# Four message-passing steps of a graph network, with edge and node updates

A Trainium2 kernel in raw Bass, and a series of changes to it. Each change is traced through the code, then its result is given.

After setup, `tables0` builds two row tables (`p_table`, `q_table`) from the node features, `I1` builds the edge state and one-hot masks, and four steps follow, each an edge part and then a node part. The edge part goes through groups of 512 edges in pairs of buffers: SP and Pool load, PE multiplies into PSUM, ACT and DVE finish each group, and DVE adds window sums into `agg`. The node part goes through five chunks of 640 nodes, updates `xc`, and in all but the last step rewrites the two tables. Within a part, named semaphores with running counts order the engines. Between parts every engine waits on `phase`, which SP alone increments, and a flag computed from the destination indices selects an extra general path.

## The inputs

The reference program's inputs, by name, type and shape:

~~~text
x: float32 [3125, 128]
src: int32 [50000]
dst: int32 [50000]
edge_attr_4: float32 [50000, 4]
L0_gnn_enc_W: float32 [4, 128]
L0_gnn_enc_b: float32 [128]
L0_gnn_eW1: float32 [384, 256]
L0_gnn_eb1: float32 [256]
L0_gnn_eW2: float32 [256, 128]
L0_gnn_eb2: float32 [128]
L0_gnn_eg: float32 [128]
L0_gnn_ebeta: float32 [128]
L0_gnn_nW1: float32 [256, 256]
L0_gnn_nb1: float32 [256]
L0_gnn_nW2: float32 [256, 128]
L0_gnn_nb2: float32 [128]
L0_gnn_ng: float32 [128]
L0_gnn_nbeta: float32 [128]
~~~

## The kernel

This version passes the check below. Parts that the changes do not touch are left out, as marked.

~~~python
from contextlib import ExitStack
import concourse.bass as bass
from concourse import mybir
F32, F16, F8, I32 = mybir.dt.float32, mybir.dt.float16, mybir.dt.float8e4, mybir.dt.int32
ALU = mybir.AluOpType
ACT = mybir.ActivationFunctionType
AX = mybir.AxisListType
ds = bass.ds
P = 128
N, E = 3125, 50000
D, H, RAW, STEPS, EPS = 128, 256, 4, 4, 1e-5
TPG = 4
GE = TPG * P
G1 = -(-E // GE)
NT = -(-N // P)
NPAD = NT * P
G2 = (E + NT * (GE - 1)) // GE
G2 += G2 % 2
BIG = float(1 << 20)
LAST = E - (G1 - 1) * GE
CH = 5
NCH = NT // CH
CW = CH * P
EP, EC = 125, 400
RSQRT_SEED = float(0x5F3759DF)
FIRST = 3
NEWTON = 3
NEWTON_OPS = 2 + 3 * NEWTON
def build_program(nc, x_in, src_in, dst_in, attr_in, enc_W, enc_b, eW1, eb1, eW2, eb2, eg, ebeta,
                  nW1, nb1, nW2, nb2, ng, nbeta, out):
    ctx = ExitStack()
    with ctx:
        def sb(name, shape, dt):
            return ctx.enter_context(nc.sbuf_tensor(name, shape, dt))
        def sem(name):
            return ctx.enter_context(nc.semaphore(name))
        def dram(name, shape, dt):
            return nc.dram_tensor(name, shape, dt, kind="Internal").ap()
# ... lines 39 to 53 left out
        win = sb("win", [1, P], I32)
        flag = sb("flag", [1, 1], I32)
        w1_hi = sb("w1_hi", [P, H], F16)
        w1_lo = sb("w1_lo", [P, H], F16)
# ... lines 58 to 81 left out
        def take(words, dt=F32):
            a = cut[0]
            cut[0] += words
            assert cut[0] <= 13000, cut[0]
            v = arena[:, a:a + words]
            return v if dt == F32 else v.bitcast(dt)
        h32 = [take(2 * GE).rearrange("p (k e) -> p k e", k=2) for _ in range(2)]
        hh = [take(GE, F16).rearrange("p (k e) -> p k e", k=2) for _ in range(2)]
# ... lines 90 to 140 left out
        def gtake(words, dt=F32):
            a = gcut[0]
            gcut[0] += words
            assert gcut[0] <= 15616
            v = gp[:, a:a + words]
            return v if dt == F32 else v.bitcast(dt)
        g_rec = gtake(EC * 8, I32).rearrange("p (e w) -> p e w", w=8)
        g_dst = gtake(EC, I32)
        g_src = gtake(EC, I32)
        g_attr = gtake(EC * RAW, I32).rearrange("p (e w) -> p e w", w=RAW)
        g_q = gtake(EC)
        g_mask = gtake(EC)
        g_scan = gtake(EC)
        g_acc = gtake(EC)
        g_pos = gtake(EC, I32)
        g_ones = gtake(EC)
        g_cnt = gtake(NT)
        g_tot = gtake(NT)
# ... lines 159 to 167 left out
        psum = ctx.enter_context(nc.psum_tensor("psum", [P, 8, 512], F32))
        def ps_h(k):
            return psum[:, 2 * k:2 * k + 2, :]
        def ps_v(k):
            return psum[:, 4 + k, :]
        ps_t = psum[:, 6, :].bitcast(F16)
        ps_a = psum[:, 7, :]
        class Sems:
            def __init__(self, prefix):
                self.prefix, self.made = prefix, {}
            def __call__(self, name):
                if name not in self.made:
                    self.made[name] = sem(f"{self.prefix}_{name}")
                return self.made[name]
        SU = Sems("setup")
        GS = Sems("general")
        Z = Sems("init")
        E1, E2 = Sems("edge"), Sems("edge2")
        ND = Sems("node")
        phase = sem("phase")
        block = ctx.enter_context(nc.Block())
        def fence(eng):
            eng.wait_ge(SU("flag"), 1)
        def newton(dve, v, y, tmp, chain, base):
            n = [0]
            def done(i):
                i.then_inc(chain, 1)
                n[0] += 1
                dve.wait_ge(chain, base + n[0])
            done(dve.tensor_scalar(v, v, 1.0 / D, EPS, ALU.mult, ALU.add))
            done(dve.tensor_scalar(y.bitcast(I32), v.bitcast(I32), -0.5, RSQRT_SEED, ALU.mult, ALU.add))
            for _ in range(NEWTON):
                done(dve.tensor_tensor(tmp, y, y, ALU.mult))
                done(dve.scalar_tensor_tensor(tmp, tmp, -0.5, v, ALU.mult, ALU.mult))
                done(dve.scalar_tensor_tensor(y, tmp, 1.5, y, ALU.add, ALU.mult))
            assert n[0] == NEWTON_OPS
        def setup_sp(sp):
            def load(dst, src, name="w"):
                sp.dma_start(dst, src).then_inc(SU(name), 16)
# ... lines 207 to 232 left out
            sp.wait_ge(SU("xrows"), 32)
            sp.wait_ge(SU("flag"), 1)
            with sp.If(sp.value_load(flag[0:1, 0:1], min_val=0, max_val=1) > 0):
                general_sp(sp)
            with sp.Else():
                na = E * RAW
                sp.dma_start(attr_p[0:E, :].rearrange("e w -> (e w)").rearrange("(a b) -> a b", a=100),
# ... lines 240 to 247 left out
            sp.wait_ge(SU("weights"), 1)
            sp.sem_inc(phase, 1)
        NW = 16 * (15 + 2 * TPG)
        def general_sp(sp):
# ... lines 252 to 259 left out
            sp.wait_ge(GS("filled"), 16 * len(range(0, G2 * GE // 8, P)))
            sp.sem_inc(GS("ready"), 1)
            sp.wait_ge(GS("sorted"), 1)
            sp.dma_start(g_all, records.rearrange("(g e) w -> g e w", e=GE)).then_inc(GS("back"), 16)
# ... lines 264 to 266 left out
        def setup_pool(pool):
# ... lines 268 to 277 left out
            pool.affine_select(out=ident32[:, :], in_=ident32[:, :], compare_op=ALU.not_equal, fill=1.0,
                               base=0, pattern=[[-1, P]], channel_multiplier=1).then_inc(SU("ident"), 1)
            pool.wait_ge(SU("flag"), 1)
            with pool.If(pool.value_load(flag[0:1, 0:1], min_val=0, max_val=1) > 0):
                general_pool(pool)
            with pool.Else():
                pool.nop()
        def general_pool(pool):
            pool.memset(g_tri[:, :], 1.0).then_inc(GS("tri"), 1)
            pool.wait_ge(GS("tri"), 1)
            pool.affine_select(out=g_tri[:, :], in_=g_tri[:, :], compare_op=ALU.is_ge, fill=0.0,
                               base=-1, pattern=[[1, P]], channel_multiplier=-1).then_inc(GS("tri"), 1)
            pool.wait_ge(GS("pos"), 1)
            pool.wait_ge(GS("ready"), 1)
            with pool.Fori(0, EC // 2) as j:
                for k in range(2):
                    pool.wait_ge(GS(f"put{k}"), 16 * j)
                    pool.tensor_copy(g_stage[k], g_rec[:, ds(2 * j + k, 1), :].rearrange("p a w -> p (a w)")).then_inc(GS("staged"), 1)
                    pool.tensor_copy(g_spos[k], g_pos[:, ds(2 * j + k, 1)]).then_inc(GS("staged"), 1)
                    pool.wait_ge(GS("staged"), 4 * j + 2 * k + 2)
                    pool.indirect_dma_start(out=records, out_offset=bass.IndirectOffsetOnAxis(ap=g_spos[k][0:EP, :], axis=0),
                                            in_=g_stage[k][0:EP, :], in_offset=None).then_inc(GS(f"put{k}"), 16)
            for k in range(2):
                pool.wait_ge(GS(f"put{k}"), 16 * (EC // 2))
            pool.sem_inc(GS("sorted"), 1)
        def setup_dve(dve):
            chain = SU("dve")
            n = [0]
            def done(i):
                i.then_inc(chain, 1)
                n[0] += 1
                dve.wait_ge(chain, n[0])
            done(dve.memset(red, 0.0))
# ... lines 311 to 322 left out
            done(dve.tensor_scalar(red[:, 0:1], red[:, 0:1], float(N - P), None, ALU.min))
            done(dve.tensor_reduce(red[0:G1, 1:2], d_grp[0:G1, 0:LAST], AX.X, ALU.max))
            done(dve.tensor_reduce(red[0:G1 - 1, 2:3], d_grp[0:G1 - 1, LAST:GE], AX.X, ALU.max))
            done(dve.tensor_tensor(red[0:G1, 1:2], red[0:G1, 1:2], red[0:G1, 2:3], ALU.max))
            done(dve.tensor_tensor(red[0:G1, 3:4], red[0:G1, 1:2], red[0:G1, 0:1], ALU.subtract))
            dve.sem_inc(SU("width"), 1)
            dve.wait_ge(SU("widthT"), 1)
            done(dve.tensor_reduce(red[0:1, 4:5], psum[0:1, 0, 0:G1], AX.X, ALU.max))
            dve.tensor_scalar(flag[0:1, 0:1], red[0:1, 4:5], float(P - 1), None, ALU.is_gt).then_inc(SU("flag"), 1)
            dve.wait_ge(SU("flag"), 1)
            dve.wait_ge(SU("w"), NW)
            done(dve.tensor_copy(w1_hi[:, :], tmpw[:, 0:H]))
            done(dve.tensor_tensor(w1_lo[:, :], tmpw[:, 0:H], w1_hi[:, :], ALU.subtract))
            w2 = tmpv[:, 0:2 * D].rearrange("p (k f) -> p k f", k=2)
            def centre(w, cols):
                done(dve.tensor_reduce(cols, w, AX.X, ALU.add))
                done(dve.tensor_scalar(cols, cols, -1.0 / D, None, ALU.mult))
# ... lines 340 to 358 left out
            pair_p_bias(done, dve)
            dve.sem_inc(SU("weights"), 1)
            with dve.If(dve.value_load(flag[0:1, 0:1], min_val=0, max_val=1) > 0):
                general_dve(dve)
            with dve.Else():
                dve.nop()
            c2 = SU("dve2")
            m = [0]
            def done2(i):
                i.then_inc(c2, 1)
                m[0] += 1
                dve.wait_ge(c2, m[0])
# ... lines 371 to 376 left out
            dve.tensor_copy(rel16.rearrange("g (t p) -> g t p", t=TPG),
                            d_grp.rearrange("g (p t) -> g t p", t=TPG)).then_inc(SU("rel"), 1)
            dve.sem_inc(SU("grp"), 1)
            dve.wait_ge(SU("relT"), 1)
            dve.tensor_copy(rel_all[:, :, 0:G2], psum[:, 2, :].rearrange("p (t g) -> p t g", t=TPG)[:, :, 0:G2]).then_inc(SU("cols"), 1)
# ... lines 382 to 387 left out
        def pair_p_bias(done, dve):
            done(dve.tensor_copy(p_bias[0:1, :], p_bias32[:, :]))
            done(dve.tensor_tensor(d_row[:, :], p_bias32[:, :], p_bias[0:1, :], ALU.subtract))
            done(dve.tensor_copy(p_bias[32:33, :], d_row[:, :]))
        def general_dve(dve):
            c = GS("dve")
            n = [0]
            def done(i):
                i.then_inc(c, 1)
                n[0] += 1
                dve.wait_ge(c, n[0])
# ... lines 399 to 411 left out
            for b in range(NT):
                done(dve.tensor_scalar(g_mask[0:EP, :], g_q[0:EP, :], float(b), None, ALU.is_equal))
                done(dve.tensor_tensor_scan(g_scan[0:EP, :], g_ones[0:EP, :], g_mask[0:EP, :], 0.0, ALU.mult, ALU.add))
                done(dve.tensor_copy(g_cnt[0:EP, b:b + 1], g_scan[0:EP, EC - 1:EC]))
                done(dve.tensor_tensor(g_scan[0:EP, :], g_scan[0:EP, :], g_mask[0:EP, :], ALU.mult))
                done(dve.tensor_tensor(g_acc[0:EP, :], g_acc[0:EP, :], g_scan[0:EP, :], ALU.add))
            dve.sem_inc(GS("counts"), 1)
            dve.wait_ge(GS("sums"), 1)
            done(dve.tensor_scalar(g_tot[0:EP, :], psum[0:EP, 1, 0:NT], float(GE - 1), None, ALU.add))
# ... lines 421 to 434 left out
        def setup_pe(pe):
# ... lines 436 to 439 left out
            pe.matmul(psum[0:1, 1, 0:H], beta_col[:, :], tmpw[:, 0:H], start=True, stop=True).then_inc(SU("betaw"), 1)
            pe.wait_ge(SU("flag"), 1)
            with pe.If(pe.value_load(flag[0:1, 0:1], min_val=0, max_val=1) > 0):
                pe.wait_ge(GS("counts"), 1)
                pe.wait_ge(GS("tri"), 2)
                pe.matmul(psum[:, 0, 0:NT], g_tri[0:EP, :], g_cnt[0:EP, :], start=True, stop=True)
                pe.matmul(psum[0:EP, 1, 0:NT], g_ones[0:EP, 0:EP], g_cnt[0:EP, :], start=True, stop=True).then_inc(GS("sums"), 1)
            with pe.Else():
                pe.nop()
            pe.wait_ge(SU("grp"), 1)
# ... lines 450 to 456 left out
        class Init:
            def __init__(self, S, first, last):
                self.S, self.first, self.last = S, first // 2, last // 2
            def loop(self, eng, body):
                with eng.Fori(self.first, self.last) as q:
                    for k in range(2):
                        body(eng, q, k)
            def sp(self, sp):
                S = self.S
                def load(q, k):
                    g = 2 * q + k
                    sp.wait_ge(S("atT"), 2 * q)
                    fence(sp)
                    sp.dma_start(at_in[k][:, 0:TPG * RAW],
                                 attr_p.rearrange("(g p t) w -> g p (t w)", p=P, t=TPG)[ds(g, 1), :, :].rearrange("a p w -> (a p) w")).then_inc(S(f"at{k}"), 16)
                    sp.wait_ge(S("oht"), 2 * q)
                    fence(sp)
                    sp.dma_start(rel_b[k], rel_rows[ds(g, 1), :].rearrange("a e -> (a e)").partition_broadcast(P)).then_inc(S(f"rb{k}"), 16)
                def store(q, k):
                    g = 2 * q + k
                    sp.wait_ge(S("oht"), 2 * q + k + 1)
                    sp.wait_ge(S("oh"), 2 * q + k + 1)
                    fence(sp)
                    for m01, here in ((onehot, oh0), (onehot_t, oht0)):
                        sp.dma_start(m01[ds(g, 1), :, :].rearrange("a p c -> (a p) c"), here[k].bitcast(F32)).then_inc(S(f"oh{k}"), 16)
                    sp.wait_ge(S("lo"), 2 * q + k + 1)
                    fence(sp)
                    sp.dma_start(state[ds(g, 1), :, :].rearrange("a p c -> (a p) c"), st0[k].rearrange("p t c -> p (t c)")).then_inc(S(f"st{k}"), 16)
                for k in range(2):
                    load(self.first, k)
                with sp.Fori(self.first + 1, self.last) as q:
                    for k in range(2):
                        load(q, k)
# ... lines 490 to 497 left out
            def pe(self, pe):
                S = self.S
                def body(pe, q, k):
                    m = 2 * q + k
                    pe.wait_ge(S(f"at{k}"), 16 * q + 16)
                    pe.wait_ge(S("atc"), m - k)
                    pe.transpose(psum[0:TPG * RAW + 1, k, 0:P], at_in[k], ident32[:, :]).then_inc(S("atT"), 1)
                    pe.wait_ge(S("atc"), m + 1)
                    pe.wait_ge(S("enc"), m - k)
                    pe.matmul(psum[:, 2 + k, :], atT[k][0:TPG * RAW + 1, :], enc_bd[:, :, :].rearrange("a t f -> a (t f)"),
                              start=True, stop=True).then_inc(S("encm"), 1)
                    pe.wait_ge(S("oh"), m + 1)
                    pe.wait_ge(S("deg"), m - k)
                    fence(pe)
                    for t in range(TPG):
                        i = pe.matmul(psum[:, 4 + k, 0:P], ones16[:, :], oh0[k][:, t * P:(t + 1) * P],
                                      start=t == 0, stop=t == TPG - 1)
                    i.then_inc(S("degm"), 1)
                pe.wait_ge(S("one"), 2)
                self.loop(pe, body)
            def act(self, act):
                S = self.S
# ... lines 520 to 531 left out
            def dve(self, dve):
                S = self.S
                def body(dve, q, k):
# ... lines 535 to 538 left out
                    dve.wait_ge(S("rel"), m + 1)
                    fence(dve)
                    for t in range(TPG):
                        i = dve.tensor_scalar(oh0[k][:, t * P:(t + 1) * P], node_iota[:, :], rel_now[k][:, t:t + 1],
                                              None, ALU.is_equal, saturate=False)
                    i.then_inc(S("oh"), 1)
                    dve.wait_ge(S(f"rb{k}"), 16 * q + 16)
                    fence(dve)
                    dve.tensor_scalar(oht0[k], rel_b[k], part_iota[:, :], None,
                                      ALU.is_equal, saturate=False).then_inc(S("oht"), 1)
# ... lines 549 to 561 left out
        class Edge:
            def __init__(self, S, g0, n):
                self.S, self.g0, self.n = S, g0, n
                assert n % 2 == 0
            def loop(self, eng, body, pairs):
                first, last = FIRST, self.n // 2
                for i in range(first):
                    body(i)
                with eng.Fori(first, last) as i:
                    body(i)
                for i in range(last, pairs):
                    body(i)
            def has(self, m, lo=0):
                return not isinstance(m, int) or lo <= m < self.n
# ... lines 576 to 590 left out
                def store(m, k):
                    sp.wait_ge(S("el"), c(m) + 1)
                    fence(sp)
                    sp.dma_start(state[ds(m + self.g0, 1), :, :].rearrange("a p c -> (a p) c"),
                                 st_out[k].rearrange("p t c -> p (t c)")).then_inc(S(f"out{k}"), 16)
                def load_sum(m, k):
                    if self.has(m - 2):
                        sp.wait_ge(S("sum"), c(m) - 1)
                        fence(sp)
                    sp.dma_start(oh[k].bitcast(F32), onehot[ds(m + self.g0, 1), :, :].rearrange("a p c -> (a p) c")).then_inc(S(f"oh{k}"), 16)
                load(0, 0)
                load(1, 1)
                def body(i):
                    for k in range(2):
                        if self.has(2 * i + 2 + k):
                            load(2 * i + 2 + k, k)
                        if self.has(2 * i - 2 + k):
                            load_sum(2 * i - 2 + k, k)
                            store(2 * i - 2 + k, k)
# ... lines 610 to 620 left out
            def pool(self, pool, s):
                S, n = self.S, self.n
                c = lambda m: s * n + m
                def body(i):
                    for k in range(2):
                        m = 2 * i + k
                        if self.has(m - 2):
                            pool.wait_ge(S("src"), c(m) - 1)
                            fence(pool)
                        pool.tensor_copy(idx_now[k], idx_all[:, ds(m + self.g0, 1), :].rearrange("p a t -> p (a t)")).then_inc(S("idx"), 1)
                        pool.wait_ge(S("idx"), c(m) + 1)
                        fence(pool)
                        for t in range(TPG):
                            pool.indirect_dma_start(
# ... lines 635 to 637 left out
                for i in range(2):
                    body(i)
                with pool.Fori(2, n // 2) as i:
                    body(i)
            def pe(self, pe, s):
# ... lines 643 to 645 left out
                def A(m, k, i):
                    if not self.has(m):
                        return
                    pe.wait_ge(S(f"st{k}"), 16 * cp(i) + 16)
                    if self.has(m - 1):
# ... lines 651 to 656 left out
                def B(m, k, i):
                    if not self.has(m):
                        return
                    pe.wait_ge(S(f"q{k}"), 32 * cp(i) + 32)
                    if self.has(m - 2):
                        pe.wait_ge(S("hh"), c(m) - 1)
                    fence(pe)
                    for half in range(2):
                        for p in range(2):
# ... lines 666 to 682 left out
                def C(m, k):
                    if not self.has(m):
                        return
                    if self.has(m - 2):
                        pe.wait_ge(S("scaled"), c(m) - 1)
                    pe.matmul(ps_v(k), ones16[0:64, :], v_bias[:, :], start=True, stop=False, skip_group_check=True)
                    pe.wait_ge(S("hl"), c(m) + 1)
                    for t in range(TPG):
                        for half in range(2):
                            for h, w in ((hh, w2_hi), (hh, w2_lo), (hl, w2_hi)):
                                x = pe.matmul(ps_v(k)[:, t * P:(t + 1) * P], h[k][:, half, t * P:(t + 1) * P], w[:, half, :],
                                              start=False, stop=half == 1 and h is hl, skip_group_check=True)
                    x.then_inc(S("v"), 1)
                def Dm(m, k, i):
                    if not self.has(m):
                        return
                    pe.wait_ge(S("el"), c(m) + 1)
                    if self.has(m - 1):
                        pe.wait_ge(S("added"), c(m))
                    pe.wait_ge(S(f"oh{k}"), 16 * cp(i) + 16)
                    fence(pe)
                    for t in range(TPG):
                        for p in range(2):
                            x = pe.matmul(ps_a[:, 0:P], st_out[k][:, t, p * D:(p + 1) * D], oh[k][:, t * P:(t + 1) * P],
                                          start=t == 0 and p == 0, stop=t == TPG - 1 and p == 1, skip_group_check=True)
                    x.then_inc(S("sum"), 1)
                A(0, 0, 0)
# ... lines 710 to 719 left out
                for i in range(first):
                    body(i)
                with pe.Fori(first, last) as i:
                    body(i)
                for i in range(last, n // 2 + 2):
                    body(i)
            def act(self, act, s):
                S, n = self.S, self.n
                c = lambda m: s * n + m
                def silu32(m, k):
                    if self.has(m):
                        act.wait_ge(S("h"), c(m) + 1)
                        if self.has(m - 2):
                            act.wait_ge(S("hl"), c(m) - 1)
                        act.activation(h32[k], ps_h(k), ACT.Silu).then_inc(S("h32"), 1)
                def silu16(m, k):
                    if self.has(m):
                        if self.has(m - 2):
                            act.wait_ge(S("v"), c(m) - 1)
                        act.activation(hh[k], ps_h(k), ACT.Silu).then_inc(S("hh"), 1)
                def evac(m, k):
                    if self.has(m):
                        act.wait_ge(S("transposed"), c(m) + 1)
                        if self.has(m - 2):
                            act.wait_ge(S("h"), c(m) - 1)
                        act.copy(eT[k].rearrange("p k e -> p (k e)"), ps_t[:, :]).then_inc(S("eT"), 1)
                def square(m, k):
                    if self.has(m):
                        act.wait_ge(S("v"), c(m) + 1)
                        if self.has(m - 1):
                            act.wait_ge(S("ssq"), c(m))
                        act.activation(sq, ps_v(k), ACT.Square).then_inc(S("sq"), 1)
                def cast(m, k):
                    if self.has(m):
                        act.wait_ge(S("new"), c(m) + 1)
                        if self.has(m - 2):
                            act.wait_ge(S("sum"), c(m) - 1)
                            act.wait_ge(S(f"out{k}"), 16 * (s * (n // 2) + i_of(m, k)))
                        act.copy(st_out[k][:, :, 0:D], e_new[k].rearrange("p (t f) -> p t f", t=TPG)).then_inc(S("eh"), 1)
                def i_of(m, k):
                    return m // 2 if isinstance(m, int) else cast_i[0]
                cast_i = [0]
                evac(0, 0)
# ... lines 763 to 775 left out
                for i in range(first):
                    body(i)
                with act.Fori(first, last) as i:
                    body(i)
                for i in range(last, n // 2 + 1):
                    body(i)
            def dve(self, dve, s):
# ... lines 783 to 786 left out
                def low(m, k):
                    if self.has(m):
                        dve.wait_ge(S("h32"), c(m) + 1)
                        dve.wait_ge(S("hh"), c(m) + 1)
                        if self.has(m - 2):
                            dve.wait_ge(S("v"), c(m) - 1)
                        dve.tensor_tensor(hl[k], h32[k], hh[k], ALU.subtract).then_inc(S("hl"), 1)
                def sums(m, k):
                    if self.has(m):
                        dve.wait_ge(S("sq"), c(m) + 1)
                        dve.tensor_reduce(nv[:, 4 * k:4 * k + 4], sq.rearrange("p (t f) -> p t f", t=TPG), AX.X, ALU.add).then_inc(S("ssq"), 1)
# ... lines 798 to 805 left out
                def add_new(m, k):
                    if self.has(m):
                        dve.wait_ge(S("scaled"), c(m) + 1)
                        dve.wait_ge(S("resid"), c(m) + 1)
                        dve.tensor_tensor(e_new[k], e_new[k], resid[k], ALU.add).then_inc(S("new"), 1)
                def residual(m, k, i):
                    if self.has(m):
                        dve.wait_ge(S(f"st{k}"), 16 * cp(i) + 16)
                        if self.has(m - 2):
                            dve.wait_ge(S("new"), c(m) - 1)
                        dve.tensor_tensor(resid[k].rearrange("p (t f) -> p t f", t=TPG), st_in[k][:, :, 0:D],
                                          st_in[k][:, :, D:2 * D], ALU.add).then_inc(S("resid"), 1)
                def low_new(m, k):
                    if self.has(m):
                        dve.wait_ge(S("eh"), c(m) + 1)
                        dve.tensor_tensor(st_out[k][:, :, D:2 * D], e_new[k].rearrange("p (t f) -> p t f", t=TPG),
                                          st_out[k][:, :, 0:D], ALU.subtract).then_inc(S("el"), 1)
                def add_window(m, k):
                    if self.has(m):
                        dve.wait_ge(S("sum"), c(m) + 1)
                        if self.has(m - 1):
                            dve.wait_ge(S("added"), c(m))
                        fence(dve)
                        w = dve.value_load(win[0:1, ds(m + self.g0, 1)], min_val=0, max_val=N - P)
                        dve.tensor_tensor(agg[:, ds(w, P)], agg[:, ds(w, P)], ps_a[:, 0:P], ALU.add).then_inc(S("added"), 1)
# ... lines 831 to 852 left out
        HW_ = CW // 2
        def ps_n(hf, m):
            return psum[:, 2 * hf + m, 0:HW_]
        def ps_u(t):
            return psum[:, 4 + t // 4, (t % 4) * P:(t % 4) * P + P]
        def ps_x(t):
            return psum[:, t % 2, 0:P]
        def ps_p(t):
            return psum[:, 6 + t % 2, :]
        def rows_of(ap, c):
            return ap[ds(c * CW, CW), :].rearrange("(t p) f -> p t f", p=P)
        class Node:
            def __init__(self, S, update, tables, final):
                self.S, self.update, self.tables, self.final = S, update, tables, final
                self.before = NCH if update else 0
            def sp(self, sp, s):
                S = self.S
                with sp.Fori(0, NCH) as c:
                    a = s * NCH + c
                    b = a + self.before
                    if self.update:
                        sp.wait_ge(S("hid"), 2 * a)
                        fence(sp)
                        sp.dma_start(xTc, x_cols[:, ds(c * CW, CW)]).then_inc(S("ldT"), 16)
                    sp.wait_ge(S("xT") if self.tables else S("fin"), CH * b if self.tables else c)
                    sp.wait_ge(S("xst"), 16 * b)
                    fence(sp)
                    sp.dma_start(xc, rows_of(x_rows, c)).then_inc(S("ld"), 16)
                    if self.final:
                        sp.dma_start(x0c[:, 0:CH, :], rows_of(x0_rows, c)).then_inc(S("ld0"), 16)
                        sp.wait_ge(S("fin"), c + 1)
                        fence(sp)
                        sp.dma_start(rows_of(out_pad, c), xc).then_inc(S("xst"), 16)
                    elif self.update:
                        sp.wait_ge(S("xn"), a + 1)
                        fence(sp)
                        sp.dma_start(rows_of(x_rows, c), xc).then_inc(S("xst"), 16)
                    else:
                        sp.sem_inc(S("xst"), 16)
                    if self.tables:
                        for t in range(CH):
                            sp.wait_ge(S("plo"), CH * b + t + 1)
                            fence(sp)
                            for k, table in ((0, p_table), (1, q_table)):
                                sp.dma_start(table[ds(c * CW + t * P, P), :].rearrange("n (s e) -> n s e", s=2),
                                             pq[t % 2][:, :, k, :]).then_inc(S(f"tab{t % 2}"), 16)
                        sp.wait_ge(S("xT"), CH * b + CH)
                        fence(sp)
                        sp.dma_start(x_cols[:, ds(c * CW, CW)], xTn).then_inc(S("xTst"), 16)
                e = s * NCH + NCH + self.before
                sp.wait_ge(S("xst"), 16 * e)
                if self.tables:
                    sp.wait_ge(S("xTst"), 16 * e)
                    sp.wait_ge(S("tab0"), 32 * 3 * e)
                    sp.wait_ge(S("tab1"), 32 * 2 * e)
                fence(sp)
            def pe(self, pe, s):
                S = self.S
                with pe.Fori(0, NCH) as c:
                    a = s * NCH + c
                    b = a + self.before
                    if self.update:
                        pe.wait_ge(S("ldT"), 16 * a + 16)
                        for hf in range(2):
                            pe.wait_ge(S("act1"), 2 * a)
                            fence(pe)
                            for m in range(2):
                                for k in range(2):
                                    rhs = agg[:, ds(c * CW + hf * HW_, HW_)] if k else xTc[:, hf * HW_:(hf + 1) * HW_]
                                    x = pe.matmul(ps_n(hf, m), nw1[:, k, m * P:(m + 1) * P], rhs, start=k == 0, stop=k == 1)
                            x.then_inc(S("hid"), 1)
                        pe.wait_ge(S("xn"), a)
                        for t in range(CH):
                            pe.wait_ge(S("act1"), 2 * a + (1 if t < 2 else 2))
                            pe.matmul(ps_u(t), ones16[0:64, :], u_bias[:, :], start=True, stop=False, skip_group_check=True)
                            for k in range(2):
                                x = pe.matmul(ps_u(t), hN[:, k, t * P:(t + 1) * P], nw2[:, k, :], start=False, stop=k == 1,
                                              skip_group_check=True)
                            x.then_inc(S("u"), 1)
                    if self.tables:
                        if self.update:
                            pe.wait_ge(S("xn"), a + 1)
                        else:
                            pe.wait_ge(S("ld"), 16 * b + 16)
                        def turn(t):
                            if t >= 2:
                                pe.wait_ge(S("xT"), CH * b + t - 1)
                            else:
                                pe.wait_ge(S("xT"), CH * b)
                            pe.transpose(ps_x(t), xc[:, t, :], ident32[:, :]).then_inc(S("xTp"), 1)
                        turn(0)
                        for t in range(CH):
                            if t + 1 < CH:
                                turn(t + 1)
                            pe.wait_ge(S("xT"), CH * b + t + 1)
                            pe.wait_ge(S("plo"), CH * b + t - 1 if t else CH * b)
                            pe.matmul(ps_p(t), xTn[:, t * P:(t + 1) * P], w_pq[:, :, :].rearrange("p k h -> p (k h)"),
                                      start=True, stop=False, skip_group_check=True)
                            pe.matmul(ps_p(t)[:, 0:H], ones16[0:64, :], p_bias[:, :], start=False, stop=True,
                                      skip_group_check=True).then_inc(S("pq"), 1)
            def act(self, act, s):
                S = self.S
                with act.Fori(0, NCH) as c:
                    a = s * NCH + c
                    b = a + self.before
                    if self.update:
                        act.wait_ge(S("u"), CH * a)
                        for hf in range(2):
                            act.wait_ge(S("hid"), 2 * a + hf + 1)
                            for m in range(2):
                                x = act.activation(hN[:, m, hf * HW_:(hf + 1) * HW_], ps_n(hf, m), ACT.Silu, bias=nb1_col[:, m:m + 1])
                            x.then_inc(S("act1"), 1)
                        act.wait_ge(S("xn"), a)
                        for t in range(CH):
                            act.wait_ge(S("u"), CH * a + max(t + 1, 4))
                            if t:
                                act.wait_ge(S("usq"), CH * a + t)
                            act.activation(sqn, ps_u(t), ACT.Square, accum_out=stn[:, t:t + 1]).then_inc(S("usq"), 1)
                    if self.tables:
                        act.wait_ge(S("xTst"), 16 * b)
                        for t in range(CH):
                            act.wait_ge(S("xTp"), CH * b + t + 1)
                            act.copy(xTn[:, t * P:(t + 1) * P], ps_x(t)).then_inc(S("xT"), 1)
                            if t:
                                self.hi(act, b, t - 1)
                        self.hi(act, b, CH - 1)
            def hi(self, act, b, t):
                S = self.S
                act.wait_ge(S("pq"), CH * b + t + 1)
                act.wait_ge(S(f"tab{t % 2}"), 32 * ((3 if t % 2 == 0 else 2) * b + t // 2))
                act.copy(pq[t % 2][:, 0, :, :], ps_p(t).rearrange("p (k h) -> p k h", k=2)).then_inc(S("phi"), 1)
            def dve(self, dve, s):
                S = self.S
                with dve.Fori(0, NCH) as c:
# ... lines 987 to 997 left out
                        dve.wait_ge(S(self.cname), base + 1)
                        dve.tensor_tensor(un, un, nbeta_all, ALU.add).then_inc(S(self.cname), 1)
                        dve.wait_ge(S(self.cname), base + 2)
                        dve.tensor_tensor(xc, xc, un, ALU.add).then_inc(S("xn"), 1)
                    if self.final:
                        dve.wait_ge(S("xn"), a + 1)
                        dve.wait_ge(S("ld0"), 16 * c + 16)
                        n = [base + 2]
                        def done(i):
                            i.then_inc(S(self.cname), 1)
                            n[0] = n[0] + 1
                            dve.wait_ge(S(self.cname), n[0])
                        done(dve.tensor_tensor(xc, xc, x0c, ALU.add))
                        for t in range(CH):
                            x = dve.bn_stats(bst[:, t, :], xc[:, t, :])
                        done(x)
                        for t in range(CH):
                            x = dve.bn_aggr(bag[:, t, :], bst[:, t, :])
                        done(x)
                        done(dve.tensor_scalar(stn[:, 0:CH], bag[:, :, 1:2].rearrange("p t s -> p (t s)"), float(D), None, ALU.mult))
                        newton(dve, stn[:, 0:CH], nvn[:, 0:CH], ntn[:, 0:CH], S("newton2"), NEWTON_OPS * c)
                        for t in range(CH):
                            x = dve.tensor_scalar(xc[:, t, :], xc[:, t, :], bag[:, t, 0:1], nvn[:, t:t + 1], ALU.subtract, ALU.mult)
                        x.then_inc(S("fin"), 1)
                    if self.tables:
                        for t in range(CH):
                            dve.wait_ge(S("phi"), CH * b + t + 1)
                            dve.tensor_tensor(pq[t % 2][:, 1, :, :], ps_p(t).rearrange("p (k h) -> p k h", k=2),
                                              pq[t % 2][:, 0, :, :], ALU.subtract).then_inc(S("plo"), 1)
            cname = property(lambda self: "step_final" if self.final else "step")
            def dve_ops(self):
                return 6 if self.final else 2
        x0_rows = dram("x0_rows", [NPAD, D], F32)
        out_pad = dram("out_pad", [NPAD, D], F32)
        tables0 = Node(ND, False, True, False)
        node_mid = Node(ND, True, True, False)
        node_end = Node(ND, True, False, True)
        def edge_end(s):
            return 3 + 2 * s + 1
        def general_or_not(eng, then):
            with eng.If(eng.value_load(flag[0:1, 0:1], min_val=0, max_val=1) > 0):
                then()
            with eng.Else():
                eng.nop()
        def run(eng, name, setup, before_edges=None):
            sp = name == "sp"
            def part(obj, *args):
                f = obj.__class__.__dict__.get(name)
                if f is not None:
                    f(obj, eng, *args)
            if setup:
                setup(eng)
            eng.wait_ge(phase, 1)
            part(tables0, 0)
            if sp:
                eng.sem_inc(phase, 1)
            eng.wait_ge(phase, 2)
            part(I1)
            general_or_not(eng, lambda: part(I2))
            if sp:
                eng.dma_start(degree, agg[:, :]).then_inc(SU("deg"), 16)
                eng.wait_ge(SU("deg"), 16)
                eng.sem_inc(phase, 1)
            def step(s, node, ns):
                eng.wait_ge(phase, 3 + 2 * s)
                if sp:
                    eng.dma_start(agg[:, :], degree).then_inc(SU("degin"), 16)
                if name == "dve":
                    k = SU("bias")
                    dve_b = s * 5
                    eng.tensor_tensor(beta_sum[:, :], beta_sum[:, :], beta_col[:, :], ALU.add).then_inc(k, 1)
                    eng.tensor_tensor(p_bias32[:, :], p_bias32[:, :], beta_w1[:, :], ALU.add).then_inc(k, 1)
                    eng.wait_ge(k, dve_b + 2)
                    n = [dve_b + 2]
                    def done(i):
                        i.then_inc(k, 1)
                        n[0] = n[0] + 1
                        eng.wait_ge(k, n[0])
                    pair_p_bias(done, eng)
                    eng.wait_ge(SU("degin"), 16 * s + 16)
                    eng.tensor_scalar(agg[:, :], agg[:, :], beta_sum[:, :], None, ALU.mult).then_inc(SU("seeded"), 1)
                    eng.wait_ge(SU("seeded"), s + 1)
                part(S1, s)
                general_or_not(eng, lambda: part(S2, s))
                if sp:
                    eng.sem_inc(phase, 1)
                eng.wait_ge(phase, 3 + 2 * s + 1)
                part(node, ns)
                if sp:
                    eng.sem_inc(phase, 1)
            with eng.Fori(0, STEPS - 1) as s:
                step(s, node_mid, s)
            step(STEPS - 1, node_end, STEPS - 1)
            if sp:
                eng.dma_start(out, out_pad[0:N, :]).then_inc(SU("out"), 16)
                eng.wait_ge(SU("out"), 16)
        def setup_sp2(sp):
            sp.dma_start(x0_rows[0:N, :], x_in).then_inc(SU("x0"), 16)
            sp.wait_ge(SU("dvezero"), 1)
            sp.dma_start(x0_rows[N:NPAD, :], zero[0:NPAD - N, 0:D]).then_inc(SU("x0"), 16)
            sp.wait_ge(SU("x0"), 32)
            setup_sp(sp)
        @block.sync
        def _(sp):
            run(sp, "sp", setup_sp2)
        @block.gpsimd
        def _(pool):
            run(pool, "pool", setup_pool)
        @block.vector
        def _(dve):
            run(dve, "dve", setup_dve)
        @block.scalar
        def _(act):
            run(act, "act", None)
        @block.tensor
        def _(pe):
            run(pe, "pe", setup_pe)
_INS = ['x', 'src', 'dst', 'edge_attr_4', 'L0_gnn_enc_W', 'L0_gnn_enc_b', 'L0_gnn_eW1', 'L0_gnn_eb1',
        'L0_gnn_eW2', 'L0_gnn_eb2', 'L0_gnn_eg', 'L0_gnn_ebeta', 'L0_gnn_nW1', 'L0_gnn_nb1', 'L0_gnn_nW2',
        'L0_gnn_nb2', 'L0_gnn_ng', 'L0_gnn_nbeta']
def kernel(**inputs):
    import numpy as _np
    import concourse.bacc as _bacc
    from concourse import mybir as _mybir
    from concourse.bass_utils import run_bass_kernel_spmd as _run
    nc = _bacc.Bacc("TRN2", target_bir_lowering=False, num_devices=1)
    arrays, args = {}, []
    for name in _INS:
        a = _np.ascontiguousarray(inputs[name])
        arrays[f"in_{name}"] = a
        args.append(nc.dram_tensor(f"in_{name}", a.shape, _mybir.dt.from_np(a.dtype), kind="ExternalInput").ap())
    args.append(nc.dram_tensor("out_0", (N, D), _mybir.dt.float32, kind="ExternalOutput").ap())
    build_program(nc, *args)
    r = _run(nc, [arrays], core_ids=[0])
    return r.results[0]["out_0"]
~~~

## The check

Each version is built for the chip and then run in the instruction-level simulator with its race detector on. The run must end, and the outputs must be finite and agree with the reference within bounds. A version can fail by a data race (a PSUM bank conflict among them), a semaphore race, a deadlock, NaN or inf, wrong values, a read of memory that it has not written, or a refusal by the build. The simulator fills memory that was never written with NaN and refuses most reads of bytes that still belong to an earlier tile.

## Change 1, to the kernel above

This one passes the check and is taken as given; a later change starts from it.

~~~diff
--- before.py
+++ after.py
@@ -1032,8 +1032,6 @@
         tables0 = Node(ND, False, True, False)
         node_mid = Node(ND, True, True, False)
         node_end = Node(ND, True, False, True)
-        def edge_end(s):
-            return 3 + 2 * s + 1
         def general_or_not(eng, then):
             with eng.If(eng.value_load(flag[0:1, 0:1], min_val=0, max_val=1) > 0):
                 then()
~~~

## Change 2, to the kernel above

~~~diff
--- before.py
+++ after.py
@@ -885,14 +885,12 @@
                         sp.dma_start(rows_of(out_pad, c), xc).then_inc(S("xst"), 16)
                     elif self.update:
                         sp.wait_ge(S("xn"), a + 1)
-                        fence(sp)
                         sp.dma_start(rows_of(x_rows, c), xc).then_inc(S("xst"), 16)
                     else:
                         sp.sem_inc(S("xst"), 16)
                     if self.tables:
                         for t in range(CH):
                             sp.wait_ge(S("plo"), CH * b + t + 1)
-                            fence(sp)
                             for k, table in ((0, p_table), (1, q_table)):
                                 sp.dma_start(table[ds(c * CW + t * P, P), :].rearrange("n (s e) -> n s e", s=2),
                                              pq[t % 2][:, :, k, :]).then_inc(S(f"tab{t % 2}"), 16)
~~~

The change removes `fence(sp)` in `Node.sp` before the store of `xc` to `x_rows` and before the stores of `pq` to the tables. Two things are to be checked: whether the wait on `xn` alone holds the store until the last write of `xc`, and whether the wait on `plo` alone holds the table stores until both halves of `pq[t % 2]` are written.

`NT` is 25 and `CH` is 5, so `NCH` is 5 and `a` is `5 * s + c`. In `Node.dve` the update of a chunk ends with `dve.tensor_tensor(xc, xc, un, ALU.add).then_inc(S("xn"), 1)`, one increment a chunk, so `xn` reaches `a + 1` when this chunk's add completes. The store sits under `elif self.update:`, where `self.final` is false, so the further writes of `xc` under `if self.final:` are not issued. The wait on `xn` covers the last write. The removed line asked for `flag` at 1, a wait SP had already passed in `setup_sp`.

For the tables, ACT's `hi` writes `pq[t % 2][:, 0, :, :]` and increments `phi`. DVE waits for `phi` at `CH * b + t + 1`, writes `pq[t % 2][:, 1, :, :]` and increments `plo`. `tables0` supplies the first 25 increments, and `b = a + 5` counts them. SP's wait for `plo` at `CH * b + t + 1` therefore follows both halves. ACT overwrites a slot only after its `tab` wait, 32 per tile, so the stores have finished reading it.

Verdict: it passes the check.

Result: the version passed the check.

## Change 3, on top of change 1

~~~diff
--- before.py
+++ after.py
@@ -184,10 +184,11 @@
         Z = Sems("init")
         E1, E2 = Sems("edge"), Sems("edge2")
         ND = Sems("node")
+        fenced = sem("fenced")
         phase = sem("phase")
         block = ctx.enter_context(nc.Block())
         def fence(eng):
-            eng.wait_ge(SU("flag"), 1)
+            eng.sem_inc(fenced, 1)
         def newton(dve, v, y, tmp, chain, base):
             n = [0]
             def done(i):
@@ -295,6 +296,7 @@
                     pool.tensor_copy(g_stage[k], g_rec[:, ds(2 * j + k, 1), :].rearrange("p a w -> p (a w)")).then_inc(GS("staged"), 1)
                     pool.tensor_copy(g_spos[k], g_pos[:, ds(2 * j + k, 1)]).then_inc(GS("staged"), 1)
                     pool.wait_ge(GS("staged"), 4 * j + 2 * k + 2)
+                    fence(pool)
                     pool.indirect_dma_start(out=records, out_offset=bass.IndirectOffsetOnAxis(ap=g_spos[k][0:EP, :], axis=0),
                                             in_=g_stage[k][0:EP, :], in_offset=None).then_inc(GS(f"put{k}"), 16)
             for k in range(2):
@@ -875,6 +877,7 @@
                         fence(sp)
                         sp.dma_start(xTc, x_cols[:, ds(c * CW, CW)]).then_inc(S("ldT"), 16)
                     sp.wait_ge(S("xT") if self.tables else S("fin"), CH * b if self.tables else c)
+                    fence(sp)
                     sp.wait_ge(S("xst"), 16 * b)
                     fence(sp)
                     sp.dma_start(xc, rows_of(x_rows, c)).then_inc(S("ld"), 16)
@@ -901,9 +904,12 @@
                         sp.dma_start(x_cols[:, ds(c * CW, CW)], xTn).then_inc(S("xTst"), 16)
                 e = s * NCH + NCH + self.before
                 sp.wait_ge(S("xst"), 16 * e)
+                fence(sp)
                 if self.tables:
                     sp.wait_ge(S("xTst"), 16 * e)
+                    fence(sp)
                     sp.wait_ge(S("tab0"), 32 * 3 * e)
+                    fence(sp)
                     sp.wait_ge(S("tab1"), 32 * 2 * e)
                 fence(sp)
             def pe(self, pe, s):
@@ -1007,6 +1013,7 @@
                             i.then_inc(S(self.cname), 1)
                             n[0] = n[0] + 1
                             dve.wait_ge(S(self.cname), n[0])
+                            fence(dve)
                         done(dve.tensor_tensor(xc, xc, x0c, ALU.add))
                         for t in range(CH):
                             x = dve.bn_stats(bst[:, t, :], xc[:, t, :])
@@ -1051,13 +1058,17 @@
                 eng.sem_inc(phase, 1)
             eng.wait_ge(phase, 2)
             part(I1)
+            if sp:
+                eng.sem_inc(phase, 1)
+            eng.wait_ge(phase, 3)
             general_or_not(eng, lambda: part(I2))
             if sp:
                 eng.dma_start(degree, agg[:, :]).then_inc(SU("deg"), 16)
                 eng.wait_ge(SU("deg"), 16)
                 eng.sem_inc(phase, 1)
             def step(s, node, ns):
-                eng.wait_ge(phase, 3 + 2 * s)
+                eng.wait_ge(phase, 4 + 3 * s)
+                fence(eng)
                 if sp:
                     eng.dma_start(agg[:, :], degree).then_inc(SU("degin"), 16)
                 if name == "dve":
@@ -1076,10 +1087,15 @@
                     eng.tensor_scalar(agg[:, :], agg[:, :], beta_sum[:, :], None, ALU.mult).then_inc(SU("seeded"), 1)
                     eng.wait_ge(SU("seeded"), s + 1)
                 part(S1, s)
+                if sp:
+                    eng.sem_inc(phase, 1)
+                eng.wait_ge(phase, 4 + 3 * s + 1)
+                fence(eng)
                 general_or_not(eng, lambda: part(S2, s))
                 if sp:
                     eng.sem_inc(phase, 1)
-                eng.wait_ge(phase, 3 + 2 * s + 1)
+                eng.wait_ge(phase, 4 + 3 * s + 2)
+                fence(eng)
                 part(node, ns)
                 if sp:
                     eng.sem_inc(phase, 1)
~~~

The change makes `fence` increment a new semaphore `fenced` instead of waiting on `flag`, adds fence calls, and adds `phase` steps after `I1` and `S1`. Two things are to be checked: whether `fenced` may be incremented from several engines with no wait or reset, and whether the thresholds `4 + 3 * s`, plus 1 and plus 2, match SP's increments of `phase`.

`fenced` is created by this diff, so older lines cannot name it, and the diff puts no wait on it. Increments from the five engines add up the same in any order, and no engine's progress depends on the total. The wait it replaces was for `flag` at 1. SP passes that in `setup_sp` before its first `sp.sem_inc(phase, 1)`, and `run` has `eng.wait_ge(phase, 1)` ahead of every part. The fence in `general_pool` follows `pool.wait_ge(SU("flag"), 1)`. No order is lost.

SP brings `phase` to 1 after setup, 2 after `tables0`, 3 after `I1` and 4 after the store of `degree`. Step `s` opens at `4 + 3 * s`. SP then adds one after `S1`, one after `S2` and one after the node part, giving 5, 6 and 7 for `s` of 0, and 7 is the opening value for `s` of 1. The last step opens at 13, which is 4 plus three steps of 3. Each increment stands before the wait that needs it, so SP never stalls on itself, and every other engine enters a part only after SP has ended the one before.

Verdict: it passes the check.

Result: the version passed the check.

## Change 4, to the kernel above

~~~diff
--- before.py
+++ after.py
@@ -915,7 +915,6 @@
                         pe.wait_ge(S("ldT"), 16 * a + 16)
                         for hf in range(2):
                             pe.wait_ge(S("act1"), 2 * a)
-                            fence(pe)
                             for m in range(2):
                                 for k in range(2):
                                     rhs = agg[:, ds(c * CW + hf * HW_, HW_)] if k else xTc[:, hf * HW_:(hf + 1) * HW_]
@@ -964,7 +963,7 @@
                             x.then_inc(S("act1"), 1)
                         act.wait_ge(S("xn"), a)
                         for t in range(CH):
-                            act.wait_ge(S("u"), CH * a + max(t + 1, 4))
+                            act.wait_ge(S("u"), CH * a + t + 1)
                             if t:
                                 act.wait_ge(S("usq"), CH * a + t)
                             act.activation(sqn, ps_u(t), ACT.Square, accum_out=stn[:, t:t + 1]).then_inc(S("usq"), 1)
~~~

The change removes `fence(pe)` before the `ps_n` matmuls in `Node.pe` and lowers ACT's wait on `u` from `max(t + 1, 4)` to `t + 1`. Two things are to be checked: whether the waits on `ldT` and `act1` suffice to order those matmuls, and whether ACT's read of `ps_u(t)` stays apart from PE's writes to the same PSUM bank.

The `ps_n` matmuls read `xTc`, which `pe.wait_ge(S("ldT"), 16 * a + 16)` holds until this chunk's load lands, and write banks 0 to 3. ACT adds 2 to `act1` per chunk, so `2 * a` means that it has read all of the previous chunk's `ps_n`. The removed fence asked for `flag` at 1, which PE had already waited for in `setup_pe`. This place holds.

`ps_u(t)` is `psum[:, 4 + t // 4, ...]`, so tiles 0 to 3 share bank 4 on all 128 partitions and tile 4 lies in bank 5. PE issues three matmuls per tile, and the last increments `u`. With `max(t + 1, 4)` ACT's first read came after all four tiles of bank 4. With `t + 1`, the wait at `t` of 0 passes at `CH * a + 1`, when tile 0 alone is finished.

PE's wait for tile 1 is `act1` at `2 * a + 1`, met before ACT's squares begin, so its matmuls write columns 128 to 255 of bank 4 while ACT squares columns 0 to 127. The Trainium skill's page "PSUM — Partial Sum Buffer" states that two engines on one bank and quadrant collide even at disjoint columns, with no arbitration. The pair is unordered, and a run on the chip goes wrong as well.

Verdict: it fails with a data race.

Result: the version failed with a data race.

~~~text
PsumBankConflict: PSUM bank conflict (core 0): Activation READ(psum) and the earlier PE WRITE(psum) both use PSUM bank 4, partitions 0-31, and nothing orders them: the earlier instruction is PE instruction #7254 and engine Activation is only synchronized with PE instructions through #7251. Two engines may not access one 2048-byte PSUM bank within the same 32-partition quadrant at the same time, reads included and whether or not their bytes overlap (here partitions 0-127 on PE and 0-127 on Activation): the bank is one single-ported RAM per partition and the hardware does not arbitrate. On trn2 the NEFF runs to completion and NRT reports TRAINIUM_NC_ERROR_TYPE_PSUM_COLLISION (NRT_EXEC_COMPLETED_WITH_ERR, code 1004), a colliding read can return corrupted data and a colliding Activation or DVE write is mostly dropped; measured for every pairing of a PE write, an Activation read or write and a DVE read or write in one block, clean across quadrants and across banks. Order the two with a semaphore wait, or put them on different banks. (neuron-cc's scheduler fences such pairs, in a pass concourse does not run; Tile serializes the accesses to each PSUM bank.)
[cut]
~~~
